# A change to a kernel

A Trainium2 kernel in raw Bass. Each change is traced through the code before it is run; then its result is given, and at the end why.

## The inputs

The reference program's inputs, by name, type and shape:

~~~text
L0_attn_x: float32 [16, 512, 256]
L0_attn_wq: float32 [256, 256]
L0_attn_bq: float32 [256]
L0_attn_wk: float32 [256, 256]
L0_attn_bk: float32 [256]
L0_attn_wv: float32 [256, 256]
L0_attn_bv: float32 [256]
L0_attn_wbeta: float32 [256, 16]
L0_attn_bbeta: float32 [16]
L0_attn_wo: float32 [256, 256]
L0_attn_bo: float32 [256]
L0_attn_w1: float32 [256, 1024]
L0_attn_b1: float32 [1024]
L0_attn_w2: float32 [1024, 256]
L0_attn_b2: float32 [256]
L0_attn_ln1_scale: float32 [256]
L0_attn_ln2_scale: float32 [256]
L0_ffn_weight: float32 [256, 256]
L0_ffn_disha: float32 [64, 256]
~~~

## The kernel

This version passes the check below. Parts that the changes do not touch are left out, as marked.

~~~python
from contextlib import ExitStack
import concourse.bass as bass
from concourse import mybir
F32 = mybir.dt.float32
F16 = mybir.dt.float16
ALU = mybir.AluOpType
ACT = mybir.ActivationFunctionType
P = 128
B, S, D, H, FF = 16, 512, 256, 16, 1024
E = D // H
C = 32
CHUNKS = S // C
G4 = 4
# ... lines 14 to 22 left out
RH = G4 // 2
# ... lines 24 to 27 left out
class Rota:
    def __init__(self, banks, filled, act_read, dve_read, phases, done):
# ... lines 30 to 33 left out
        for ph, fills in phases.items():
            counts = [[0, 0, 0] for _ in banks]
            for i, (name, kind) in enumerate(fills):
# ... lines 37 to 39 left out
                counts[b][1] += "A" in kind
# ... lines 41 to 43 left out
    def bank(self, name):
        return self.banks[self.at[name][1]]
    def count(self, name, which, p):
        ph, b, before, _, _ = self.at[name]
# ... lines 48 to 51 left out
    def on_free(self, name, p):
        _, b, _, last, _ = self.at[name]
        which = 1 if last[-1] == "A" else 2
# ... lines 55 to 67 left out
class Steps:
    def __init__(self):
        self.n = 0
    def one(self):
        self.n += 1
        return 1
def gated_delta_block(nc, A):
    x, out = A["L0_attn_x"], A["out"]
    ctx = ExitStack()
    with ctx:
        def sb(name, shape, dt=F32):
            return ctx.enter_context(nc.sbuf_tensor(name, shape, dt))
# ... lines 80 to 93 left out
        bias_in = sb("bias_in", [1, 2, D])
        bias_rows = sb("bias_rows", [1, 2, 2, D], F16)
        ones_row = sb("ones_row", [1, P], F16)
        wqkv = sb("wqkv", [P, 2, 3, KT, D], F16)
        wbeta = sb("wbeta", [P, 2, KT, P], F16)
        wo = sb("wo", [P, 2, KT, D], F16)
        w1 = sb("w1", [P, 2, KT, FF], F16)
        w2 = sb("w2", [P, 2, MT, D], F16)
        wffn = sb("wffn", [P, 2, KT, D], F16)
        xa = sb("xa", [P, G4, D])
# ... lines 104 to 138 left out
            blocks = flat[:, 0:HH * bw].rearrange("p (h z u n) -> p h z u n", h=HH, z=2, n=P)
            diag = flat[:, :].rearrange("p (h w) -> p h w", h=HH)[:, :, 0:bw].rearrange("p h (v n) -> p h v n", n=P)
            return flat, blocks, diag
# ... lines 142 to 148 stand in the diff
        hd = sb("hd", [P, 2, KT, B * C], F16)
        ge = sb("ge", [P, 2, 2, HN])
        gg = sb("gg", [P, 2, MT, HN], F16)
        mv2, sdy, rdy = sb("mv2", [P, G4, 2]), sb("sdy", [P, G4]), sb("rdy", [P, G4])
        bn6d = sb("bn6d", [P, G4, 6])
# ... lines 154 to 168 left out
        xd_loaded, lnx_ready, ssq_ready = sem("xd_loaded"), sem("lnx_ready"), sem("ssq_ready")
        sdr_ready, hs1_ready = sem("sdr_ready"), sem("hs1_ready")
        gl_ready, y_stats, sdy_ready = sem("gl_ready"), sem("y_stats"), sem("sdy_ready")
        hs2_ready, out_stored, xd_free = sem("hs2_ready"), sem("out_stored"), sem("xd_free")
        dve_step, pool_step = sem("dve_step"), sem("pool_step")
# ... lines 174 to 180 stand in the diff
        t_fills = [(f"TF{i}", "AV") for i in range(4)]
        d2_fills = [("w20", "V")] + [(f"w11{m}", "A") for m in range(4)] + [("w21", "V"), ("h20", "AV"), ("h21", "AV"),
                                                           ("ff0", "V"), ("ff1", "V")]
# ... lines 184 to 188 left out
        def before_cd(ph, c):
# ... lines 190 to 192 left out
            return [("D1", c + (ph == "D2")), ("T", min(t, CHUNKS) if type(t) is int else t), ("D2", c)]
        ra = rota("a", [ps[4], ps[5]], {"A": a_fills}, lambda ph, c: [("A", c)])
        rd = rota("d", [ps[6], ps[7]], {"D1": d1_fills, "T": t_fills, "D2": d2_fills}, before_cd)
        def tokens(ap, c, b):
            return ap.rearrange("(r b) t d -> b t r d", b=BG)[b, bass.ds(c * C, C), :, :]
        def mm3(out_, lh, rh, first, last=True, skip=False):
            passes = ((0, 0), (0, 1), (1, 0))
            for n, (a, b) in enumerate(passes):
                ins = nc.tensor.matmul(out_, lh(a), rh(b), start=first and n == 0,
                                       stop=last and n == 2, skip_group_check=skip)
# ... lines 203 to 206 left out
            return nc.tensor.matmul(out_[hp], in_, ident[hp, hp], start=True, stop=True)
        def sp_load_a(sp, c, first=False):
            if not first:
# ... lines 210 to 223 stand in the diff
            for h in range(2):
                n = f"hT{h}"
                pe.wait_ge(hs_ready, a * G4 + (h + 1) * RH)
                pe.wait_ge(*ra.on_free(n, a))
                for r in range(RH):
                    for t in range(KT):
                        s = (r * KT + t) * P
                        ins = nc.tensor.transpose(ra.bank(n)[:, s:s + P],
                                                  xa[:, h * RH + r, t * P:(t + 1) * P], ident[:, :])
# ... lines 233 to 245 left out
        def pe_beta(pe, a):
            pe.wait_ge(*ra.on_free("beta", a))
            for t in range(KT):
                ins = mm3(ra.bank("beta")[:, :], lambda z: wbeta[:, z, t, :], lambda z: hf[:, z, t, :],
                          t == 0, t == KT - 1)
            ins.then_inc(ra.filled("beta"), 1)
# ... lines 252 to 260 left out
        def pe_norms_back(pe, a):
            for g in range(KT):
                n = f"kr{g}"
                pe.wait_ge(rn_ready, a * KT + g + 1)
                pe.wait_ge(*ra.on_free(n, a))
                for r in range(G4):
                    ins = nc.tensor.transpose(ra.bank(n)[:, r * P:(r + 1) * P], ksq[:, g, r * P:(r + 1) * P],
                                              ident[:, :])
                ins.then_inc(ra.filled(n), 1)
        def pe_gram(pe, a, r):
            pe.wait_ge(kblk_ready, a * G4 + r + 1)
            for g in range(KT):
                n = f"G{r}{g}"
                pe.wait_ge(*ra.on_free(n, a))
                for b in range(BG):
                    u = g * BG + b
                    ins = mm3(ra.bank(n)[:, b * P:(b + 1) * P],
                              lambda z: kblk[:, z, u, :, :].rearrange("p q t -> p (q t)"),
                              lambda z: kqm[:, z, u, :, :, :].rearrange("p h a t -> p (h a t)"), True)
                ins.then_inc(ra.filled(n), 1)
# ... lines 281 to 321 left out
        def pe_u(pe, c, r):
# ... lines 323 to 334 left out
        def pe_s_and_o(pe, c, k, r):
# ... lines 336 to 355 left out
        def pe_out_proj(pe, d):
            for h in range(2):
                n = f"x1{h}"
                pe.wait_ge(o_ready, d * G4 + (h + 1) * RH)
                pe.wait_ge(*rd.on_free(n, d))
                for r in range(RH):
                    add_row(rd.bank(n)[:, r * D:(r + 1) * D], 0)
                    for t in range(KT):
                        ins = mm3(rd.bank(n)[:, r * D:(r + 1) * D], lambda z: of[:, z, h * RH + r, t, :],
                                  lambda z: wo[:, z, t, :], False, t == KT - 1)
                ins.then_inc(rd.filled(n), 1)
        def pe_turn_d(pe, d, tag, ready):
            for h in range(2):
                n = f"{tag}{h}"
                pe.wait_ge(ready, d * G4 + (h + 1) * RH)
                pe.wait_ge(*rd.on_free(n, d))
                for r in range(RH):
                    for t in range(KT):
                        s = (r * KT + t) * P
                        ins = nc.tensor.transpose(rd.bank(n)[:, s:s + P], x1[:, h * RH + r, t * P:(t + 1) * P],
                                                  ident[:, :])
                ins.then_inc(rd.filled(n), 1)
        def pe_w1(pe, d, h, fills):
            pe.wait_ge(*rd.on_dve(f"h1{h}", d))
# ... lines 380 to 388 left out
        def pe_w2(pe, d, h, r):
# ... lines 390 to 393 left out
            add_row(rd.bank(n)[:, r * D:(r + 1) * D], 1)
            for m in range(MT):
                ins = mm3(rd.bank(n)[:, r * D:(r + 1) * D], lambda z: gg[:, z, m, r * P:(r + 1) * P],
                          lambda z: w2[:, z, m, :], False, m == MT - 1)
            if r == RH - 1:
                ins.then_inc(rd.filled(n), 1)
        def pe_ffn(pe, d):
            for h in range(2):
                n = f"ff{h}"
                pe.wait_ge(*rd.on_dve(f"h2{h}", d))
                pe.wait_ge(*rd.on_free(n, d))
                for r in range(RH):
                    s = (h * RH + r) * P
                    for t in range(KT):
                        ins = mm3(rd.bank(n)[:, r * D:(r + 1) * D], lambda z: hd[:, z, t, s:s + P],
                                  lambda z: wffn[:, z, t, :], t == 0, t == KT - 1)
                ins.then_inc(rd.filled(n), 1)
        def pe_chunk(pe, c, k, t=True, a=True, d=True):
# ... lines 412 to 432 stand in the diff
            pe_ksqs(pe, c, k, 0)
            if d:
                pe_w2(pe, c - 1, 0, 0)
            pe_u(pe, c, 0)
            if d:
                pe_w2(pe, c - 1, 0, 1)
            pe_s_and_o(pe, c, k, 0)
            pe_ksqs(pe, c, k, 1)
            if d:
                pe_w1(pe, c - 1, 1, [0, 1])
            pe_u(pe, c, 1)
            if d:
                pe_w1(pe, c - 1, 1, [2, 3])
            pe_s_and_o(pe, c, k, 1)
# ... lines 447 to 449 left out
            pe_u(pe, c, 2)
            if d:
# ... lines 452 to 465 stand in the diff
            return tile[:, z, :, h * HN:(h + 1) * HN].rearrange("p t (r n) -> p t r n", r=RH)
        def act_norm1(act, a):
            act.wait_ge(stats_ready, a + 1)
            nc.scalar.activation(sd1[:, :], mv[:, :, 1], ACT.Sqrt, bias=eps_ln[:, 0:1]).then_inc(sd1_ready, 1)
# ... lines 470 to 478 left out
        def act_keys(act, a):
            act.wait_ge(kn_split, a)
            for g in range(KT):
                n = f"k{g}"
                bias = qkv_bias[:, 0, g:g + 1]
                act.wait_ge(*ra.on_filled(n, a))
                nc.scalar.activation(kraw[:, g, :], ra.bank(n)[:, :], ACT.Identity, bias=bias)
                nc.scalar.activation(ksq[:, g, :], ra.bank(n)[:, :], ACT.Square,
                                     bias=bias).then_inc(ra.act_read(n), 1)
        def act_queries(act, a, k):
            for g in range(KT):
                n = f"q{g}"
                act.wait_ge(*ra.on_filled(n, a))
                nc.scalar.activation(kq[:, 0, k, 1, g, :], ra.bank(n)[:, :], ACT.Identity,
                                     bias=qkv_bias[:, 1, g:g + 1]).then_inc(ra.act_read(n), 1)
# ... lines 494 to 498 left out
        def act_values(act, a, k):
            for g in range(KT):
                n = f"v{g}"
                act.wait_ge(*ra.on_filled(n, a))
                nc.scalar.activation(vf[:, k, g, :], ra.bank(n)[:, :], ACT.Identity,
                                     bias=qkv_bias[:, 2, g:g + 1]).then_inc(ra.act_read(n), 1)
        def act_beta(act, a):
            act.wait_ge(*ra.on_filled("beta", a))
            act.wait_ge(beta_ready, a)
            nc.scalar.activation(beta_f[:, :], ra.bank("beta")[:, :], ACT.Tanh, bias=beta_bias[:, 0:1],
                                 scale=0.5).then_inc(ra.act_read("beta"), 1)
        def act_keys_high(act, a, k):
            for g in range(KT):
                act.wait_ge(*ra.on_dve(f"kr{g}", a))
                nc.scalar.activation(kq[:, 0, k, 0, g, :], kraw[:, g, :], ACT.Copy).then_inc(knhi_ready, 1)
        def act_gram(act, a, r):
            for g in range(KT):
                n = f"G{r}{g}"
                act.wait_ge(*ra.on_filled(n, a))
                src = ra.bank(n)[:, :].rearrange("p (b h s) -> p b h s", b=BG, h=HH)[:, :, :, 0:C]
                dst = gram.rearrange("p (b g h) i -> p b g h i", b=B, g=KT)
                nc.scalar.activation(dst[:, r * BG:(r + 1) * BG, g, :, :], src,
                                     ACT.Copy).then_inc(ra.act_read(n), 1)
        def act_p_high(act, a, k, r):
            act.wait_ge(*ra.on_dve(f"G{r}0", a))
            act.wait_ge(*ra.on_dve(f"G{r}1", a))
            nc.scalar.activation(p_part(0, k, r), ptmp[:, :, :, :], ACT.Copy).then_inc(phi_ready, 1)
# ... lines 526 to 537 left out
        def act_state(act, c):
            act.wait_ge(ds_done, c * G4)
            nc.scalar.activation(st[:, 0, :], state[:, :], ACT.Copy).then_inc(sh_ready, 1)
# ... lines 541 to 547 left out
        def act_t_blocks(act, c, r):
            act.wait_ge(u_filled, c * G4 + r)
            if r == 0:
                act.wait_ge(*rd.on_act("TF3", c))
            for q in range(Q4):
                ins = nc.scalar.activation(tblk[:, 0, :, q, :], tt[:, 0, r * UN:(r + 1) * UN, :], ACT.Copy,
                                           scale=quad_col[:, q:q + 1])
            ins.then_inc(thi_ready, 1)
# ... lines 556 to 558 left out
        def act_u(act, c, r):
            act.wait_ge(u_filled, c * G4 + r + 1)
            nc.scalar.activation(uc[:, r % 2, 0, :], ubank[:, 0:UN * E], ACT.Copy).then_inc(uh_ready, 1)
        def act_o(act, c, r, d):
            act.wait_ge(o_filled, c * G4 + r + 1)
            if d:
                act.wait_ge(*rd.on_filled(f"x1{r // RH}", c - 1))
            src = xbank[r % 2][:, :].rearrange("p (b g s) -> p g b s", b=BG, g=KT)[:, :, :, C:2 * C]
            dst = of[:, 0, r, :, :].rearrange("p g (b t) -> p g b t", b=BG)
            nc.scalar.activation(dst, src, ACT.Copy).then_inc(oh_ready, 1)
# ... lines 569 to 575 stand in the diff
            for r in range(G4):
                act.wait_ge(*rd.on_dve(f"x1{r // RH}", d))
                nc.scalar.activation(ge[:, r // 2, r % 2, :], x1[:, r, :], ACT.Square,
                                     accum_out=ssq[:, r:r + 1]).then_inc(ssq_ready, 1)
            act.wait_ge(ssq_ready, (d + 1) * G4)
            nc.scalar.activation(sdr[:, :], ssq[:, :], ACT.Sqrt, bias=eps_rms[:, 0:1],
                                 scale=1.0 / D).then_inc(sdr_ready, 1)
        def act_turned_d(act, d, tag):
            for h in range(2):
                n = f"{tag}{h}"
                act.wait_ge(*rd.on_filled(n, d))
                nc.scalar.activation(col_halves(hd, 0, h), row_halves(rd.bank(n)),
                                     ACT.Copy).then_inc(rd.act_read(n), 1)
        def act_gelu(act, d, h, fills):
            for m2 in fills:
# ... lines 591 to 594 left out
                for j in range(2):
                    m = m2 * 2 + j
                    nc.scalar.activation(ge[:, m2 % 2, j, :], rd.bank(n)[:, j * HN:(j + 1) * HN],
                                         ACT.Gelu_apprx_tanh, bias=b1_cols[:, m:m + 1])
                    ins = nc.scalar.activation(gg[:, 0, m, :], rd.bank(n)[:, j * HN:(j + 1) * HN],
                                               ACT.Gelu_apprx_tanh, bias=b1_cols[:, m:m + 1])
                ins.then_inc(rd.act_read(n), 1)
        def act_norm_y(act, d):
# ... lines 603 to 630 stand in the diff
            act_t_blocks(act, c, 0)
            act_r(act, c, 0)
            act_u(act, c, 0)
            act_t_blocks(act, c, 1)
            act_o(act, c, 0, d)
            act_r(act, c, 1)
            if d:
                act_gelu(act, c - 1, 1, [0, 1])
            act_u(act, c, 1)
            act_t_blocks(act, c, 2)
            if d:
# ... lines 642 to 662 stand in the diff
            V.tensor_copy(rsd[:, k, :], rstd[:, :])
            V.scalar_tensor_tensor(out=nmr[:, k, :], in0=mv[:, :, 0], scalar=-1.0, in1=rstd[:, :],
                                   op0=ALU.mult, op1=ALU.mult).then_inc(dve_step, own.one())
            dve.wait_ge(dve_step, own.n)
        def dve_norm1(dve, a):
            dve.wait_ge(x_loaded, a * (16 * BG) + 16 * BG)
            for r in range(G4):
                V.bn_stats(bn6[:, r, :], xa[:, r, :]).then_inc(dve_step, own.one())
# ... lines 671 to 674 left out
        def dve_norm2(dve, a):
            dve.wait_ge(sd1_ready, a + 1)
            V.reciprocal(rstd[:, :], sd1[:, :]).then_inc(dve_step, own.one())
            dve.wait_ge(dve_step, own.n)
            V.tensor_tensor(ms[:, :], mv[:, :, 1], rstd[:, :], ALU.mult).then_inc(dve_step, own.one())
            dve.wait_ge(dve_step, own.n)
            V.tensor_tensor(ms[:, :], ms[:, :], rstd[:, :], ALU.mult).then_inc(dve_step, own.one())
            dve.wait_ge(dve_step, own.n)
            V.tensor_scalar(ms[:, :], ms[:, :], EPS_RMS, None, ALU.add).then_inc(ms_ready, 1)
        def dve_norm3(dve, a):
            dve.wait_ge(sd2_ready, a + 1)
            V.reciprocal(rr[:, :], sd2[:, :]).then_inc(dve_step, own.one())
            dve.wait_ge(dve_step, own.n)
            V.tensor_tensor(rr[:, :], rr[:, :], rstd[:, :], ALU.mult).then_inc(dve_step, own.one())
            dve.wait_ge(dve_step, own.n)
            for r in range(G4):
                V.tensor_scalar(xa[:, r, :], xa[:, r, :], mv[:, r, 0:1], rr[:, r:r + 1],
                                ALU.subtract, ALU.mult).then_inc(hs_ready, 1)
# ... lines 693 to 698 left out
        def dve_queries(dve, a, k):
            for g in range(KT):
                n = f"q{g}"
                dve.wait_ge(*ra.on_act(n, a))
                V.scalar_tensor_tensor(out=kq[:, 1, k, 1, g, :], in0=ra.bank(n)[:, :],
                                       scalar=qkv_bias[:, 1, g:g + 1], in1=kq[:, 0, k, 1, g, :],
                                       op0=ALU.add, op1=ALU.subtract).then_inc(ra.dve_read(n), 1)
        def dve_norms(dve, a):
            for g in range(KT):
                dve.wait_ge(*ra.on_act(f"ks{g}", a))
            V.tensor_scalar(sdk[:, :, :], sdk[:, :, :], EPS_K, None, ALU.add).then_inc(dve_step, own.one())
            dve.wait_ge(dve_step, own.n)
            V.reciprocal(rnk[:, :, :], sdk[:, :, :]).then_inc(dve_step, own.one())
            dve.wait_ge(dve_step, own.n)
            for g in range(KT):
                dst = ksq[:, g, :].rearrange("p (h e) -> p h e", e=E)
                V.tensor_copy(dst, rnk[:, g, :].unsqueeze(2).to_broadcast([P, G4 * 8, E])).then_inc(rn_ready, 1)
        def dve_beta(dve, a):
            dve.wait_ge(*ra.on_act("beta", a))
            V.tensor_scalar(beta_f[:, :], beta_f[:, :], 0.5, 0.5, ALU.mult, ALU.add).then_inc(dve_step, own.one())
            dve.wait_ge(dve_step, own.n)
            V.transpose(beta_t[:, :, :].rearrange("p b t -> p (b t)"), beta_f[:, :]).then_inc(dve_step, own.one())
            dve.wait_ge(dve_step, own.n)
            V.tensor_copy(beta_j[:, :].rearrange("p (b g) -> p b g", g=KT * HH),
                          beta_t[:, :, 0:KT * HH]).then_inc(beta_ready, 1)
        def dve_keys(dve, a):
            for g in range(KT):
                n = f"kr{g}"
                dve.wait_ge(*ra.on_filled(n, a))
                V.tensor_tensor(kraw[:, g, :], kraw[:, g, :], ra.bank(n)[:, :], ALU.mult).then_inc(ra.dve_read(n), 1)
        def dve_keys_low(dve, a, k):
            dve.wait_ge(knhi_ready, a * KT + KT)
            V.tensor_tensor(kq[:, 1, k, 0, :, :], kraw[:, :, :], kq[:, 0, k, 0, :, :],
                            ALU.subtract).then_inc(kn_split, 1)
            dve.wait_ge(kn_split, a + 1)
        def dve_key_blocks(dve, a, k, r, first=False):
# ... lines 735 to 746 left out
        def dve_p_mask(dve, a, r):
            dve.wait_ge(p_ready, a * G4 + r)
            for g in range(KT):
                n = f"G{r}{g}"
                dve.wait_ge(*ra.on_act(n, a))
                src = ra.bank(n)[:, :].rearrange("p (u s) -> p u s", s=2 * C)[:, :, C:2 * C]
                V.tensor_tensor(ptmp[:, g, :, :], src, causal[:, :].unsqueeze(1).to_broadcast([P, BG * HH, C]),
                                ALU.mult).then_inc(ra.dve_read(n), 1)
        def dve_p_low(dve, a, k, r):
            dve.wait_ge(phi_ready, a * G4 + r + 1)
            V.tensor_tensor(p_part(1, k, r), ptmp[:, :, :, :], p_part(0, k, r), ALU.subtract).then_inc(p_ready, 1)
        def dve_state(dve, c):
            dve.wait_ge(sh_ready, c + 1)
            V.tensor_tensor(st[:, 1, :], state[:, :], st[:, 0, :], ALU.subtract).then_inc(dve_step, own.one())
# ... lines 761 to 786 left out
        def dve_r(dve, c, k, r):
# ... lines 788 to 790 left out
            V.tensor_tensor(rf[:, :, :].rearrange("p (b g) t -> p b g t", b=BG), val, src,
                            ALU.subtract).then_inc(dve_step, own.one())
# ... lines 793 to 799 left out
        def dve_kj(dve, c, k, r):
            dve.wait_ge(ds_done, c * G4 + r)
            for z in range(2):
                V.transpose(kj[:, z, :, :].rearrange("p (g b) t -> p g (b t)", g=KT),
                            kq[:, z, k, 0, :, r * P:(r + 1) * P]).then_inc(dve_step, own.one())
# ... lines 805 to 809 left out
        def dve_u(dve, c, r):
            dve.wait_ge(uh_ready, c * G4 + r + 1)
            V.tensor_tensor(uc[:, r % 2, 1, :], ubank[:, 0:UN * E], uc[:, r % 2, 0, :],
                            ALU.subtract).then_inc(dve_step, own.one())
            dve.wait_ge(o_filled, c * G4 + r)
            dve.wait_ge(dve_step, own.n)
            src = uc[:, r % 2, :, :].rearrange("p z (u h d) -> p h (z u) d", h=HH, d=E)
            for q in range(Q4):
                ins = V.tensor_scalar(ub_diag[:, :, :, q * C:q * C + E], src, quad_col[:, q:q + 1], None, ALU.mult)
            ins.then_inc(ublk_ready, 1)
# ... lines 820 to 824 left out
        def dve_x1(dve, d):
            dve.wait_ge(lnx_ready, d + 1)
            for h in range(2):
                n = f"x1{h}"
                dve.wait_ge(*rd.on_filled(n, d))
# ... lines 830 to 839 stand in the diff
        def dve_turned_d(dve, d, tag):
            for h in range(2):
                n = f"{tag}{h}"
                dve.wait_ge(*rd.on_act(n, d))
                V.tensor_tensor(col_halves(hd, 1, h), row_halves(rd.bank(n)), col_halves(hd, 0, h),
                                ALU.subtract).then_inc(rd.dve_read(n), 1)
        def dve_gelu(dve, d, h, fills):
            for m2 in fills:
                dve.wait_ge(*rd.on_act(f"w1{h}{m2}", d))
# ... lines 849 to 881 stand in the diff
            dve_norm2(dve, a)
            dve_norm3(dve, a)
            dve_keep_norm(dve, k)
            dve_turned(dve, a)
            dve_queries(dve, a, k)
            dve_norms(dve, a)
            dve_beta(dve, a)
            dve_keys(dve, a)
            dve_keys_low(dve, a, k)
            for r in range(G4):
                dve_key_blocks(dve, a, k, r, first)
                dve_p_mask(dve, a, r)
# ... lines 894 to 930 stand in the diff
            dve_r_low(dve, c, 0)
            dve_s_blocks(dve, c, 1)
# ... lines 933 to 939 stand in the diff
            dve_r_low(dve, c, 1)
            dve_s_blocks(dve, c, 2)
            if d:
                dve_gelu(dve, l, 1, [0, 1])
            dve_u(dve, c, 1)
            dve_t_blocks(dve, c, 2)
            if d:
                dve_gelu(dve, l, 1, [2, 3])
# ... lines 948 to 950 left out
            dve_r_low(dve, c, 2)
            dve_s_blocks(dve, c, 3)
# ... lines 953 to 980 stand in the diff
                pool.wait_ge(*rd.on_filled("TF2", a - 1))
                pool.wait_ge(*rd.on_filled("TF3", a - 1))
# ... lines 983 to 986 left out
            g.tensor_tensor(al[:, :, :, :], al[:, :, :, :], beta_i.unsqueeze(3).to_broadcast([P, C, Q2, C]),
                            ALU.mult).then_inc(pool_step, pown.one())
            g.memset(tl[:, :, :, :].rearrange("p i q m -> p (i q m)"), 0.0).then_inc(pool_step, pown.one())
# ... lines 990 to 994 left out
            ins.then_inc(pool_step, pown.one())
            pool.wait_ge(pool_step, pown.n)
            for j in range(C - 1):
# ... lines 998 to 1000 left out
                g.tensor_tensor(tmp, al[:, j + 1:C, :, j:j + 1].to_broadcast(shape),
                                tl[:, j:j + 1, :, 0:cols].to_broadcast(shape), ALU.mult).then_inc(pool_step, pown.one())
                pool.wait_ge(pool_step, pown.n)
                dst = tl[:, j + 1:C, :, 0:cols]
                last = g.tensor_tensor(dst, dst, tmp, ALU.subtract)
                if j == C - 2:
                    last.then_inc(inv_ready, 1)
                else:
                    last.then_inc(pool_step, pown.one())
# ... lines 1010 to 1012 left out
        w2_in = stage_a[:, KT * FF:KT * FF + MT * D].rearrange("p (t n) -> p t n", t=MT)
        sq_in = stage_t[:, 0:6 * KT * D].rearrange("p (w t n) -> p w t n", w=6, t=KT)
        dish = stage_t[:, 3072:3072 + D]
# ... lines 1016 to 1019 left out
        loads = [(w1_in, rows(A["L0_attn_w1"])), (w2_in, rows(A["L0_attn_w2"])),
                 (sq_in[:, 0], rows(A["L0_attn_wk"])), (sq_in[:, 1], rows(A["L0_attn_wq"])),
                 (sq_in[:, 2], rows(A["L0_attn_wv"])), (sq_in[:, 3], rows(A["L0_attn_wo"])),
                 (sq_in[:, 4], rows(A["L0_ffn_weight"])), (wb_in, rows(A["L0_attn_wbeta"])),
                 (dish[0:R64, :], A["L0_ffn_disha"]), (dish[R64:P, :], A["L0_ffn_disha"]),
                 (ln_cols[:, 0, :], A["L0_attn_ln1_scale"].rearrange("(t p) -> p t", p=P)),
                 (ln_cols[:, 1, :], A["L0_attn_ln2_scale"].rearrange("(t p) -> p t", p=P)),
                 (b1_cols[:, :], A["L0_attn_b1"].rearrange("(t p) -> p t", p=P)),
                 (bias_in[:, 0, :], A["L0_attn_bo"].rearrange("(a n) -> a n", a=1)),
                 (bias_in[:, 1, :], A["L0_attn_b2"].rearrange("(a n) -> a n", a=1))]
        for i, w in enumerate(("bk", "bq", "bv")):
            loads.append((qkv_bias[:, i, :], A[f"L0_attn_{w}"].rearrange("(t p) -> p t", p=P)))
        bb = A["L0_attn_bbeta"].rearrange("(g q h a) -> g q h a", g=KT, q=Q4, a=1)
# ... lines 1033 to 1035 left out
        def _(sp):
            for dst, src in loads:
                sp.dma_start(dst, src, allow_slow_non_contiguous=True).then_inc(w_loaded, 16)
            sp.wait_ge(setup_pool, 1)
            for dst, src in late:
# ... lines 1041 to 1057 stand in the diff
            g.memset(beta_bias[:, :], 0.0).then_inc(setup_pool, 1)
            for t in (ident, quad_col, head_col, causal):
                t2 = t[:, :] if len(t.shape) == 2 else t[:, :, :]
# ... lines 1061 to 1065 left out
            ins.then_inc(pool_step, pown.one())
            pool.wait_ge(pool_step, pown.n)
            g.affine_select(out=ident[:, :], in_=ident[:, :], compare_op=ALU.not_equal, fill=1.0, base=0,
                                 pattern=[[-1, P]], channel_multiplier=1).then_inc(pool_step, pown.one())
            pool.wait_ge(pool_step, pown.n)
            hc = head_col[:, :, :].rearrange("p q h -> p (q h)")
            g.affine_select(out=hc, in_=hc, compare_op=ALU.is_ge, fill=0.0, base=0,
                                 pattern=[[-E, 8]], channel_multiplier=1).then_inc(pool_step, pown.one())
            pool.wait_ge(pool_step, pown.n)
            g.affine_select(out=hc, in_=hc, compare_op=ALU.is_ge, fill=0.0, base=E - 1,
                                 pattern=[[E, 8]], channel_multiplier=-1).then_inc(pool_step, pown.one())
            pool.wait_ge(pool_step, pown.n)
            g.affine_select(out=quad_col[:, :], in_=quad_col[:, :], compare_op=ALU.is_ge, fill=0.0, base=0,
                                 pattern=[[-C, Q4]], channel_multiplier=1).then_inc(pool_step, pown.one())
            pool.wait_ge(pool_step, pown.n)
            g.affine_select(out=quad_col[:, :], in_=quad_col[:, :], compare_op=ALU.is_ge, fill=0.0,
                                 base=C - 1, pattern=[[C, Q4]], channel_multiplier=-1).then_inc(pool_step, pown.one())
            pool.wait_ge(pool_step, pown.n)
            for q in range(Q4):
                c = causal[q * C:(q + 1) * C, :]
                g.affine_select(out=c, in_=c, compare_op=ALU.is_ge, fill=0.0, base=0,
                                     pattern=[[1, C]], channel_multiplier=-1).then_inc(pool_step, pown.one())
                pool.wait_ge(pool_step, pown.n)
            g.tensor_tensor(par_col[:, :], head_col[:, 0, :], head_col[:, 1, :], ALU.add).then_inc(pool_step, pown.one())
            for q in range(2, Q4):
                pool.wait_ge(pool_step, pown.n)
                g.tensor_tensor(par_col[:, :], par_col[:, :], head_col[:, q, :],
                                ALU.add).then_inc(pool_step, pown.one())
# ... lines 1094 to 1107 left out
            with pool.Fori(1, CHUNKS // 2) as p:
# ... lines 1109 to 1114 left out
        def _(act):
# ... lines 1116 to 1130 left out
            act_values(act, 0, 0)
            act_beta(act, 0)
            act_keys_high(act, 0, 0)
            for r in range(G4):
                act_gram(act, 0, r)
                act_p_high(act, 0, 0, r)
# ... lines 1137 to 1141 left out
            with act.Fori(1, CHUNKS // 2 - 1) as p:
                act_chunk(act, p * 2 - 1, 1)
                act_chunk(act, p * 2, 0)
            act_chunk(act, CHUNKS - 3, 1)
            act_chunk(act, CHUNKS - 2, 0, t=False)
            act_chunk(act, CHUNKS - 1, 1, t=False, a=False)
            last = CHUNKS - 1
            act_layer_norm(act, last, 1)
            act_squares(act, last)
            act_turned_d(act, last, "h1")
            act_gelu(act, last, 0, range(4))
            act_gelu(act, last, 1, range(4))
            act_norm_y(act, last)
            act_turned_d(act, last, "h2")
        @block.tensor
        def _(pe):
# ... lines 1158 to 1166 left out
            pe.wait_ge(setup_dve, 3)
            pe_turn(pe, 0)
            pe_project(pe, 0, "k")
# ... lines 1170 to 1177 stand in the diff
            pe_turn(pe, 1)
            pe_chunk(pe, 0, 0, d=False)
            with pe.Fori(1, CHUNKS // 2 - 1) as p:
                pe_chunk(pe, p * 2 - 1, 1)
                pe_chunk(pe, p * 2, 0)
            pe_chunk(pe, CHUNKS - 3, 1)
            pe_chunk(pe, CHUNKS - 2, 0, t=False)
            pe_chunk(pe, CHUNKS - 1, 1, t=False, a=False)
            last = CHUNKS - 1
            pe_out_proj(pe, last)
            pe_turn_d(pe, last, "h1", hs1_ready)
            for h in range(2):
                pe_w1(pe, last, h, range(4))
                pe_w2(pe, last, h, 0)
                pe_w2(pe, last, h, 1)
            pe_turn_d(pe, last, "h2", hs2_ready)
            pe_ffn(pe, last)
        @block.vector
        def _(dve):
# ... lines 1197 to 1199 left out
            V.memset(wb_pad.rearrange("p t h -> p (t h)"), 0.0).then_inc(dve_step, own.one())
# ... lines 1201 to 1212 left out
            for t in range(KT):
                ins = V.tensor_tensor(sq_in[:, 5, t, :], ps[4][:, t * D:(t + 1) * D], dish, ALU.add)
# ... lines 1215 to 1226 left out
            dve_norm2(dve, 1)
            dve_norm3(dve, 1)
# ... lines 1229 to 1233 left out
            with dve.Fori(1, CHUNKS // 2 - 1) as p:
# ... lines 1235 to 1238 left out
                own.n = 0
            dve_chunk(dve, CHUNKS - 3, 1)
            dve_chunk(dve, CHUNKS - 2, 0, t=False)
# ... lines 1242 to 1257 stand in the diff
def kernel(**inputs):
    import numpy as _np
# ... lines 1260 to 1272 left out
~~~

## The check

Each version is built for the chip and then run in the instruction-level simulator with its race detector on. The run must end, and the outputs must be finite and agree with the reference within bounds. A version can fail by a data race, a semaphore race, a deadlock, NaN or inf, wrong values, a read of memory that it has not written, or a refusal by the build. The simulator fills memory that was never written with NaN and refuses most reads of bytes that still belong to an earlier tile.

## Change 1, to the kernel above

~~~diff
--- before.py
+++ after.py
@@ -142,7 +142,7 @@
         kjb_flat, kjb, kjb_diag = head_blocks("kjb")
         ub_flat, ub, ub_diag = head_blocks("ub")
         of = sb("of", [P, 2, G4, KT, P], F16)
-        xd = sb("xd", [P, G4, D])
+        xd = sb("xd", [P, 2, G4, D])
         rsd, nmr = sb("rsd", [P, 2, G4]), sb("nmr", [P, 2, G4])
         x1 = sb("x1", [P, G4, D])
         ssq, sdr, rdr = sb("ssq", [P, G4]), sb("sdr", [P, G4]), sb("rdr", [P, G4])
@@ -174,7 +174,7 @@
         pe_passed = sem("pe_passed")
         own, pown = Steps(), Steps()
         a_fills = [("hT0", "AV"), ("hT1", "AV"), ("k0", "A"), ("k1", "A"), ("q0", "AV"), ("q1", "AV"),
-                   ("ks0", "A"), ("ks1", "A"), ("v0", "A"), ("v1", "A"), ("beta", "A"), ("kr0", "V"), ("kr1", "V")]
+                   ("ks0", "A"), ("ks1", "A"), ("v0", "A"), ("v1", "A"), ("kr0", "V"), ("kr1", "V"), ("beta", "A")]
         a_fills += [(f"G{r}{g}", "AV") for r in range(G4) for g in range(KT)]
         a_fills += [(f"LA{i}", "A") for i in range(4)] + [("LB", "A")]
         d1_fills = [("x10", "V"), ("x11", "V"), ("h10", "AV"), ("h11", "AV")] + [(f"w10{m}", "A") for m in range(4)]
@@ -210,14 +210,14 @@
                 sp.wait_ge(*ra.on_filled("hT1", c - 1))
             for b in range(BG):
                 sp.dma_start(xa[b * C:(b + 1) * C, :, :], tokens(x, c, b)).then_inc(x_loaded, 16)
-        def sp_load_d(sp, d):
+        def sp_load_d(sp, d, k):
             for b in range(BG):
-                sp.dma_start(xd[b * C:(b + 1) * C, :, :], tokens(x, d, b)).then_inc(xd_loaded, 16)
-        def sp_store(sp, d):
+                sp.dma_start(xd[b * C:(b + 1) * C, k, :, :], tokens(x, d, b)).then_inc(xd_loaded, 16)
+        def sp_store(sp, d, k):
             sp.wait_ge(*rd.on_dve("ff0", d))
             sp.wait_ge(*rd.on_dve("ff1", d))
             for b in range(BG):
-                sp.dma_start(tokens(out, d, b), xd[b * C:(b + 1) * C, :, :]).then_inc(out_stored, 16)
+                sp.dma_start(tokens(out, d, b), xd[b * C:(b + 1) * C, k, :, :]).then_inc(out_stored, 16)
             sp.wait_ge(out_stored, d * (16 * BG) + 16 * BG)
             sp.sem_inc(xd_free, 1)
         def pe_turn(pe, a):
@@ -412,21 +412,26 @@
             if a:
                 pe_project(pe, c + 1, "k")
                 pe_project(pe, c + 1, "q")
-            if d:
-                pe_out_proj(pe, c - 1)
-            if a:
                 pe_norms(pe, c + 1)
                 pe_project(pe, c + 1, "v")
+                pe_norms_back(pe, c + 1)
                 pe_beta(pe, c + 1)
             if d:
+                pe_out_proj(pe, c - 1)
+            if a:
+                pe_gram(pe, c + 1, 0)
+                pe_gram(pe, c + 1, 1)
+            if d:
                 pe_turn_d(pe, c - 1, "h1", hs1_ready)
-            if a:
-                pe_norms_back(pe, c + 1)
-            for r in range(G4):
-                if a:
-                    pe_gram(pe, c + 1, r)
-                if d:
-                    pe_w1(pe, c - 1, 0, [r])
+                pe_w1(pe, c - 1, 0, [0])
+            if a:
+                pe_gram(pe, c + 1, 2)
+            if d:
+                pe_w1(pe, c - 1, 0, [1])
+            if a:
+                pe_gram(pe, c + 1, 3)
+            if d:
+                pe_w1(pe, c - 1, 0, [2, 3])
             if a:
                 pe_lanes(pe, c + 1)
             pe_t(pe, c)
@@ -452,14 +457,14 @@
                 pe_w2(pe, c - 1, 1, 1)
             pe_s_and_o(pe, c, k, 2)
             pe_ksqs(pe, c, k, 3)
-            if d:
-                pe_turn_d(pe, c - 1, "h2", hs2_ready)
-            pe_u(pe, c, 3)
             if t:
                 pe_turn(pe, c + 2)
+            pe_u(pe, c, 3)
+            if d:
+                pe_turn_d(pe, c - 1, "h2", hs2_ready)
+            pe_s_and_o(pe, c, k, 3)
             if d:
                 pe_ffn(pe, c - 1)
-            pe_s_and_o(pe, c, k, 3)
         def row_halves(bank):
             return bank[:, :].rearrange("p (r t n) -> p t r n", r=RH, t=KT)
         def col_halves(tile, z, h):
@@ -569,7 +574,7 @@
         def act_layer_norm(act, d, k):
             act.wait_ge(xd_loaded, d * (16 * BG) + 16 * BG)
             for r in range(G4):
-                ins = nc.scalar.activation(x1[:, r, :], xd[:, r, :], ACT.Identity, bias=nmr[:, k, r:r + 1],
+                ins = nc.scalar.activation(x1[:, r, :], xd[:, k, r, :], ACT.Identity, bias=nmr[:, k, r:r + 1],
                                            scale=rsd[:, k, r:r + 1])
             ins.then_inc(lnx_ready, 1)
         def act_squares(act, d):
@@ -603,28 +608,38 @@
             act.wait_ge(y_stats, d + 1)
             nc.scalar.activation(sdy[:, :], mv2[:, :, 1], ACT.Sqrt, bias=eps_ln[:, 0:1]).then_inc(sdy_ready, 1)
         def act_chunk(act, c, k, t=True, a=True, d=True):
-            act_state(act, c)
+            if d:
+                act_layer_norm(act, c - 1, 1 - k)
             if a:
                 act_keys(act, c + 1)
                 act_queries(act, c + 1, 1 - k)
                 act_norms(act, c + 1)
-            if d:
-                act_layer_norm(act, c - 1, 1 - k)
+                act_values(act, c + 1, 1 - k)
+                act_keys_high(act, c + 1, 1 - k)
+            if d:
                 act_squares(act, c - 1)
             if a:
-                act_values(act, c + 1, 1 - k)
                 act_beta(act, c + 1)
+                act_gram(act, c + 1, 0)
+                act_p_high(act, c + 1, 1 - k, 0)
+                act_gram(act, c + 1, 1)
             if d:
                 act_turned_d(act, c - 1, "h1")
             if a:
-                act_keys_high(act, c + 1, 1 - k)
-            for r in range(G4):
-                if a:
-                    act_gram(act, c + 1, r)
-                if d:
-                    act_gelu(act, c - 1, 0, [r])
-                if a:
-                    act_p_high(act, c + 1, 1 - k, r)
+                act_p_high(act, c + 1, 1 - k, 1)
+            if d:
+                act_gelu(act, c - 1, 0, [0])
+            if a:
+                act_gram(act, c + 1, 2)
+                act_p_high(act, c + 1, 1 - k, 2)
+            if d:
+                act_gelu(act, c - 1, 0, [1])
+            if a:
+                act_gram(act, c + 1, 3)
+                act_p_high(act, c + 1, 1 - k, 3)
+            if d:
+                act_gelu(act, c - 1, 0, [2, 3])
+            act_state(act, c)
             if a:
                 act_lanes(act, c + 1)
             act_t(act, c)
@@ -642,21 +657,21 @@
                 act_gelu(act, c - 1, 1, [2, 3])
             act_o(act, c, 1, d)
             act_r(act, c, 2)
-            act_u(act, c, 2)
-            act_t_blocks(act, c, 3)
             if t:
                 act_norm1(act, c + 2)
-            if d:
-                act_norm_y(act, c - 1)
+            act_u(act, c, 2)
             if t:
                 act_norm2(act, c + 2)
+            act_t_blocks(act, c, 3)
+            if d:
+                act_norm_y(act, c - 1)
             act_o(act, c, 2, d)
             act_r(act, c, 3)
-            if d:
-                act_turned_d(act, c - 1, "h2")
-            act_u(act, c, 3)
             if t:
                 act_turned(act, c + 2)
+            act_u(act, c, 3)
+            if d:
+                act_turned_d(act, c - 1, "h2")
             act_o(act, c, 3, d)
         V = nc.vector
         def dve_keep_norm(dve, k):
@@ -830,10 +845,10 @@
                 rs = slice(h * RH, (h + 1) * RH)
                 V.tensor_tensor(x1[:, rs, :], rd.bank(n)[:, :].rearrange("p (r d) -> p r d", r=RH), x1[:, rs, :],
                                 ALU.add).then_inc(rd.dve_read(n), 1)
-        def dve_rms(dve, d):
+        def dve_rms(dve, d, k):
             dve.wait_ge(sdr_ready, d + 1)
             V.reciprocal(rdr[:, :], sdr[:, :]).then_inc(dve_step, own.one())
-            V.tensor_tensor(xd[:, :, :], xd[:, :, :], x1[:, :, :], ALU.add).then_inc(dve_step, own.one())
+            V.tensor_tensor(xd[:, k, :, :], xd[:, k, :, :], x1[:, :, :], ALU.add).then_inc(dve_step, own.one())
             dve.wait_ge(dve_step, own.n)
             for r in range(G4):
                 V.tensor_scalar(x1[:, r, :], x1[:, r, :], rdr[:, r:r + 1], None, ALU.mult).then_inc(hs1_ready, 1)
@@ -849,33 +864,33 @@
                 ms2 = slice(m2 * 2, m2 * 2 + 2)
                 V.tensor_tensor(gg[:, 1, ms2, :], ge[:, m2 % 2, :, :], gg[:, 0, ms2, :],
                                 ALU.subtract).then_inc(gl_ready, 1)
-        def dve_y(dve, d, h):
+        def dve_y(dve, d, k, h):
             n = f"w2{h}"
             dve.wait_ge(*rd.on_filled(n, d))
             rs = slice(h * RH, (h + 1) * RH)
-            V.tensor_tensor(xd[:, rs, :], rd.bank(n)[:, :].rearrange("p (r d) -> p r d", r=RH), xd[:, rs, :],
+            V.tensor_tensor(xd[:, k, rs, :], rd.bank(n)[:, :].rearrange("p (r d) -> p r d", r=RH), xd[:, k, rs, :],
                             ALU.add).then_inc(rd.dve_read(n), 1)
             dve.wait_ge(*rd.on_dve(n, d))
             for r in range(h * RH, (h + 1) * RH):
-                V.bn_stats(bn6d[:, r, :], xd[:, r, :]).then_inc(dve_step, own.one())
+                V.bn_stats(bn6d[:, r, :], xd[:, k, r, :]).then_inc(dve_step, own.one())
         def dve_y_stats(dve, d):
             dve.wait_ge(dve_step, own.n)
             for r in range(G4):
                 ins = V.bn_aggr(mv2[:, r, :], bn6d[:, r, :])
             ins.then_inc(y_stats, 1)
-        def dve_y_norm(dve, d):
+        def dve_y_norm(dve, d, k):
             dve.wait_ge(sdy_ready, d + 1)
             V.reciprocal(rdy[:, :], sdy[:, :]).then_inc(dve_step, own.one())
             dve.wait_ge(dve_step, own.n)
             for r in range(G4):
-                V.tensor_scalar(x1[:, r, :], xd[:, r, :], mv2[:, r, 0:1], rdy[:, r:r + 1],
+                V.tensor_scalar(x1[:, r, :], xd[:, k, r, :], mv2[:, r, 0:1], rdy[:, r:r + 1],
                                 ALU.subtract, ALU.mult).then_inc(hs2_ready, 1)
-        def dve_out(dve, d):
+        def dve_out(dve, d, k):
             for h in range(2):
                 n = f"ff{h}"
                 dve.wait_ge(*rd.on_filled(n, d))
                 rs = slice(h * RH, (h + 1) * RH)
-                V.tensor_tensor(xd[:, rs, :], rd.bank(n)[:, :].rearrange("p (r d) -> p r d", r=RH), xd[:, rs, :],
+                V.tensor_tensor(xd[:, k, rs, :], rd.bank(n)[:, :].rearrange("p (r d) -> p r d", r=RH), xd[:, k, rs, :],
                                 ALU.add).then_inc(rd.dve_read(n), 1)
         def dve_a(dve, a, k, first=False):
             dve_norm1(dve, a)
@@ -894,37 +909,47 @@
                 dve_p_low(dve, a, k, r)
         def dve_chunk(dve, c, k, t=True, a=True, d=True):
             n, l = c + 1, c - 1
+            if a:
+                dve_queries(dve, n, 1 - k)
+                dve_norms(dve, n)
+                dve_keys(dve, n)
+                dve_keys_low(dve, n, 1 - k)
+                dve_key_blocks(dve, n, 1 - k, 0)
+            if d:
+                dve_x1(dve, l)
+            if a:
+                if d:
+                    dve.wait_ge(lnx_ready, l + 1)
+                dve_keep_norm(dve, 1 - k)
+                dve_beta(dve, n)
+                dve_key_blocks(dve, n, 1 - k, 1)
+                dve_p_mask(dve, n, 0)
+            if d:
+                dve_rms(dve, l, 1 - k)
+            if a:
+                dve_p_low(dve, n, 1 - k, 0)
+                dve_key_blocks(dve, n, 1 - k, 2)
+                dve_p_mask(dve, n, 1)
+            if d:
+                dve_turned_d(dve, l, "h1")
+            if a:
+                dve_p_low(dve, n, 1 - k, 1)
+                dve_key_blocks(dve, n, 1 - k, 3)
+                dve_p_mask(dve, n, 2)
+            if d:
+                dve_gelu(dve, l, 0, [0])
+            if a:
+                dve_p_low(dve, n, 1 - k, 2)
+                dve_p_mask(dve, n, 3)
+            if d:
+                dve_gelu(dve, l, 0, [1])
+            if a:
+                dve_p_low(dve, n, 1 - k, 3)
+            if d:
+                dve_gelu(dve, l, 0, [2, 3])
             dve_state(dve, c)
             dve_s_blocks(dve, c, 0)
             dve_kj(dve, c, k, 0)
-            if a:
-                dve_queries(dve, n, 1 - k)
-            if d:
-                dve_x1(dve, l)
-            if a:
-                dve_norms(dve, n)
-                if d:
-                    dve.wait_ge(lnx_ready, l + 1)
-                dve_keep_norm(dve, 1 - k)
-            if d:
-                dve_rms(dve, l)
-            if a:
-                dve_keys(dve, n)
-                dve_beta(dve, n)
-            if d:
-                dve_turned_d(dve, l, "h1")
-            if a:
-                dve_keys_low(dve, n, 1 - k)
-                dve_key_blocks(dve, n, 1 - k, 0)
-            for r in range(G4):
-                if a:
-                    if r + 1 < G4:
-                        dve_key_blocks(dve, n, 1 - k, r + 1)
-                    dve_p_mask(dve, n, r)
-                if d:
-                    dve_gelu(dve, l, 0, [r])
-                if a:
-                    dve_p_low(dve, n, 1 - k, r)
             dve_t(dve, c)
             dve_t_blocks(dve, c, 0)
             dve_r(dve, c, k, 0)
@@ -933,7 +958,7 @@
             dve_u(dve, c, 0)
             dve_t_blocks(dve, c, 1)
             if d:
-                dve_y(dve, l, 0)
+                dve_y(dve, l, 1 - k, 0)
             dve_kj(dve, c, k, 1)
             dve_o(dve, c, 0)
             dve_r(dve, c, k, 1)
@@ -953,28 +978,28 @@
             if t:
                 dve_norm1(dve, c + 2)
             dve_u(dve, c, 2)
+            if t:
+                dve_norm2(dve, c + 2)
             dve_t_blocks(dve, c, 3)
             if d:
-                dve_y(dve, l, 1)
+                dve_y(dve, l, 1 - k, 1)
                 dve_y_stats(dve, l)
             if t:
-                dve_norm2(dve, c + 2)
+                dve_norm3(dve, c + 2)
             dve_kj(dve, c, k, 3)
             if d:
-                dve_y_norm(dve, l)
-            if t:
-                dve_norm3(dve, c + 2)
+                dve_y_norm(dve, l, 1 - k)
             dve_o(dve, c, 2)
             dve_r(dve, c, k, 3)
             dve_r_low(dve, c, 3)
-            if d:
-                dve_turned_d(dve, l, "h2")
-            dve_u(dve, c, 3)
             if t:
                 dve_turned(dve, c + 2)
-            if d:
-                dve_out(dve, l)
+            dve_u(dve, c, 3)
+            if d:
+                dve_turned_d(dve, l, "h2")
             dve_o(dve, c, 3)
+            if d:
+                dve_out(dve, l, 1 - k)
         def pool_inverse(pool, a, first=False):
             g = nc.gpsimd
             if not first:
@@ -1041,17 +1066,19 @@
                 sp.dma_start(dst, src).then_inc(w_loaded, 16)
             sp_load_a(sp, 0, True)
             sp_load_a(sp, 1)
+            sp_load_d(sp, 0, 0)
             sp_load_a(sp, 2)
             with sp.Fori(1, CHUNKS // 2 - 1) as p:
-                for c in (p * 2 - 1, p * 2):
-                    sp_load_d(sp, c - 1)
+                for c, k in ((p * 2 - 1, 1), (p * 2, 0)):
+                    sp_load_d(sp, c, k)
                     sp_load_a(sp, c + 2)
-                    sp_store(sp, c - 1)
+                    sp_store(sp, c - 1, 1 - k)
             for c in range(CHUNKS - 3, CHUNKS + 1):
-                sp_load_d(sp, c - 1)
+                if c < CHUNKS:
+                    sp_load_d(sp, c, c % 2)
                 if c + 2 < CHUNKS:
                     sp_load_a(sp, c + 2)
-                sp_store(sp, c - 1)
+                sp_store(sp, c - 1, 1 - c % 2)
         @block.gpsimd
         def _(pool):
             g = nc.gpsimd
@@ -1170,8 +1197,8 @@
             pe_project(pe, 0, "q")
             pe_norms(pe, 0)
             pe_project(pe, 0, "v")
+            pe_norms_back(pe, 0)
             pe_beta(pe, 0)
-            pe_norms_back(pe, 0)
             for r in range(G4):
                 pe_gram(pe, 0, r)
             pe_lanes(pe, 0)
@@ -1242,16 +1269,16 @@
             dve_chunk(dve, CHUNKS - 1, 1, t=False, a=False)
             last = CHUNKS - 1
             dve_x1(dve, last)
-            dve_rms(dve, last)
+            dve_rms(dve, last, 1)
             dve_turned_d(dve, last, "h1")
             dve_gelu(dve, last, 0, range(4))
-            dve_y(dve, last, 0)
+            dve_y(dve, last, 1, 0)
             dve_gelu(dve, last, 1, range(4))
-            dve_y(dve, last, 1)
+            dve_y(dve, last, 1, 1)
             dve_y_stats(dve, last)
-            dve_y_norm(dve, last)
+            dve_y_norm(dve, last, 1)
             dve_turned_d(dve, last, "h2")
-            dve_out(dve, last)
+            dve_out(dve, last, 1)
 _INS = ['L0_attn_x', 'L0_attn_wq', 'L0_attn_bq', 'L0_attn_wk', 'L0_attn_bk', 'L0_attn_wv', 'L0_attn_bv',
         'L0_attn_wbeta', 'L0_attn_bbeta', 'L0_attn_wo', 'L0_attn_bo', 'L0_attn_w1', 'L0_attn_b1', 'L0_attn_w2',
         'L0_attn_b2', 'L0_attn_ln1_scale', 'L0_attn_ln2_scale', 'L0_ffn_weight', 'L0_ffn_disha']
~~~

### Trace

1. Hunks in order.
- `xd` gains a slot axis of 2 (4 KiB more per partition).
- `a_fills`: "beta" moves behind "kr0", "kr1".
- `sp_load_d`, `sp_store` take a slot `k`; semaphores `xd_loaded`, `out_stored`, `xd_free`.
- `pe_chunk`: norms_back, beta and grams move forward of out_proj, h1 and w1; `pe_turn` goes before `pe_u(3)`, h2 before `pe_s_and_o(3)`, ffn after it.
- `act_layer_norm` reads `xd[:, k, r, :]`.
- `act_chunk`, `dve_chunk` are reordered alike; `dve_rms`, `dve_y`, `dve_y_norm`, `dve_out` take `k`.
- SP program: load 0 in the prologue, load `c` (not `c-1`) in trip `c`, store `c-1`.
- Prologue on PE swaps beta and norms_back; the DVE tail passes slot 1.

2. Slots of `xd`. Trip c=1 loads chunk 1 into slot 1 and stores chunk 0 from slot 0; c=2 loads chunk 2 into slot 0 and stores chunk 1 from slot 1. The load of chunk 2 follows `sp.wait_ge(out_stored, ...)` of store 0, so slot 0 has been drained. Last trips: c=15 loads slot 1 and stores 14 from slot 0; c=16 loads nothing and stores 15 from slot 1. Compute in chunk c uses `1 - k` for chunk c-1; the tail passes 1 for chunk 15. The indices agree, and the 3-D slices keep their shapes.

3. Rota order in A. With two banks, kr0 is fill 10, kr1 11, beta 12, G00 13. PE issues turn, k, q, ks, v, `pe_norms_back`, `pe_beta`, gram, in chunk and prologue. This matches the list. kr0 needs `rn_ready` from `dve_norms`, which needs ACT's ks reads; ACT does keys, queries, norms, values before `act_keys_high`. beta waits for kr0's reader, `dve_keys`, which DVE issues before `dve_beta`. No cycle.

4. Is there a cycle between ACT, DVE and PE in the middle part? ACT: layer_norm, ..., keys_high, squares, beta, gram 0, p_high 0, gram 1, h1. DVE: keys_low, blocks 0, x1, keep_norm, beta, blocks 1, p_mask 0, rms, p_low 0, blocks 2, p_mask 1, h1. PE: beta, out_proj, gram 0, gram 1, h1. squares needs x1, which needs out_proj and `lnx_ready`, both issued earlier. rms needs sdr, which ACT gives before beta. gram 1 needs p_mask 0 to free banks, and DVE reaches it after gram 0. h1 needs `hs1_ready` from rms. Everything flows forward on the printed lines.

5. The tail of a chunk. PE: ksqs 3, turn(c+2), u 3, h2, s_and_o 3, ffn. ACT: r 3, turned, u 3, h2, o 3. DVE: r 3, turned, u 3, h2, o 3, out. norm2 on DVE stands after u 2, as on ACT, and norm3 waits for `sd2_ready` issued earlier by ACT. Same order on all three, so no lock.

6. `x1` rewritten by `act_layer_norm` at the head of chunk c. Its last reader is PE's h2 transpose of c-2; ACT's preceding `act_turned_d(..., "h2")` waited for both h2 fills at the end of chunk c-1. Closed. `nmr` slot 1-k is rewritten by `dve_keep_norm(dve, 1 - k)` only after `dve.wait_ge(lnx_ready, l + 1)`. Closed as well.

7. `xd_loaded`. Increments: four DMAs of 16 per load (`16 * BG`, BG = P/C = 4, so 64). The wait is `act.wait_ge(xd_loaded, d * (16 * BG) + 16 * BG)`: 64 for chunk 0, 128 for chunk 1. Can load 1 be in flight while load 0 is? SP issues load 0, then `sp_load_a(sp, 2)`, whose wait is `ra.on_filled("hT1", 1)`, PE's transposes of chunk 1. These depend on `x_loaded` and `hs_ready`, and not on `xd_loaded`. Then trip c=1 issues load 1 at once. Nothing has waited for load 0: the consumer, `act_layer_norm(act, 0, 0)`, is in ACT's chunk 1, and no SP wait between the two loads depends on it.

8. Values. Before load 0 has all landed, say three of its four DMAs are complete (48). Early increments of the fourth and of load 1's DMAs add 16 more, and the count is 64. If ACT had reached its wait by then, it would pass and read `xd[:, 0, r, :]` while one DMA's 32 partitions are still being written. The Trainium skill's DMA page states that completion is not FIFO per issuing engine, and that two DMAs in flight sharing one semaphore let a threshold be met by the later one's early increments. Being on the same SP queue does not by itself order the increments of the two loads.

9. A middle trip, c=5. Load 5 is issued, then `sp_load_a(sp, 7)` waits for hT1 of 6, then store 4 waits for ff0/ff1 of 4, computed in chunk 5. The wait for load 5, value 384, is in ACT's chunk 6. Trip 6 then issues load 6 with no wait on `xd_loaded` for load 5 before it on SP. So SP issues each load without a wait on `xd_loaded`.

10. Before the change, load d was followed by store d on SP, whose wait on `ff0` of d descends from ACT's layer norm of d, so load d+1 was never issued before load d was waited for. That chain is gone; the second slot removed the data need for it but kept the one semaphore. `x_loaded` still has its chain through hT1.

11. Space: `xd` adds 4 KiB per partition; the total cannot be formed from the printed lines.

12. Weighing. The reorderings and slot indices hold on the printed lines. The shared `xd_loaded` with loads 0 and 1 outstanding lets different increments bring the count to 64, the value of chunk 0's wait. A race detector that tracks order through semaphores is likely to report it as a semaphore race; an early read of `xd` would be the data race behind it. The forecast is a semaphore race.

Verdict before the run: it fails with a semaphore race (chance of passing: 10 in 100).

### Result

The version deadlocked.

~~~text
DeadlockException: Deadlock detected!
simulate(): machine quiescent with 29 timeline(s) still parked — deadlock:
  core 0 I-1006: parked on SemWait { wait: SyncWait { sync_type: semaphore, id: 148, ant_name: Some("a_filled0"), wait_mode: sem_ge_imm, wait_value: Some(7), wait_reg: None }, receive_overhead_ns: 4 }
  core 0 I-11000: parked on SemWait { wait: SyncWait { sync_type: semaphore, id: 150, ant_name: Some("a_act_read0"), wait_mode: sem_ge_imm, wait_value: Some(6), wait_reg: None }, receive_overhead_ns: 7 }
  core 0 I-2602: parked on SemWait { wait: SyncWait { sync_type: semaphore, id: 152, ant_name: Some("a_dve_read0"), wait_mode: sem_ge_imm, wait_value: Some(3), wait_reg: None }, receive_overhead_ns: 29 }
[cut]
~~~

## Trying a fix

The message is cut, but its three waits fit one prologue cycle. With beta behind kr0 and two alternating banks, `a_filled0` 7 is beta's fill, `a_act_read0` 6 its ACT read, `a_dve_read0` 3 kr0's DVE read. `pe_beta(pe, 0)` waits for kr0's read by `dve_keys`; `dve_a` still calls `dve_beta` first, which waits for `act_beta`, which waits for PE's fill. The moved `a_fills` entry set this off; `dve_chunk` was reordered, `dve_a` was not. Step 3 saw only the chunk. `dve_keys` must precede `dve_beta`; undoing the list would undo the change. Besides the deadlock there is the doubt of steps 7 to 10: loads 0 and 1 can be outstanding together on `xd_loaded`. A wait for the earlier loads' increments before each load orders them while keeping both slots.

~~~diff
--- before.py
+++ after.py
@@ -212,4 +212,5 @@
                 sp.dma_start(xa[b * C:(b + 1) * C, :, :], tokens(x, c, b)).then_inc(x_loaded, 16)
         def sp_load_d(sp, d, k):
+            sp.wait_ge(xd_loaded, d * (16 * BG))
             for b in range(BG):
                 sp.dma_start(xd[b * C:(b + 1) * C, k, :, :], tokens(x, d, b)).then_inc(xd_loaded, 16)
@@ -901,6 +902,6 @@
             dve_queries(dve, a, k)
             dve_norms(dve, a)
+            dve_keys(dve, a)
             dve_beta(dve, a)
-            dve_keys(dve, a)
             dve_keys_low(dve, a, k)
             for r in range(G4):
~~~

DVE reads kr0 before it waits for beta, so PE can fill beta, ACT can read it, and `act_keys_high` follows before `dve_keys_low`. The wait in `sp_load_d` needs only DMAs already issued; it is for 0 at the first load and adds no cycle. No memory is added. The remaining risk lies in the large reordering: ACT and DVE now start the next chunk's work before `act_state`, and a race over buffers handled in left-out lines may show. Chance of passing: 77 in 100.

The patched version passed the check.

The pass confirms that the prologue runs to its end with `dve_keys` first. The wait in `sp_load_d` is not proven needed by this run; it keeps both slots but gives up the overlap of loads 0 and 1. "Step 3 saw only the chunk" is too strong: that step names "chunk and prologue" for PE. "Undoing the list would undo the change" is too strong as well: with PE's order and ACT's order of beta put back, it would take back the move of beta, and not the second slot of `xd`. The alternation of banks and the prologue's call of `dve_a` stand in left-out lines; the counts 7, 6 and 3 of the message fit both. The patched version was not run on a chip.

## Why change 1 failed

A bank's readers must be called in an order that its fills allow, on every engine and in every copy of the sequence; the rule comes from the code. Before the change "beta" preceded "kr0", so `dve_a` was right. A chip would hang too: the Trainium skill's debugging page lists unsatisfiable semaphore waits. For a shared count, ordering the later increments after the wait or after the increments it counted is enough.

The trace in hindsight. Step 3 went wrong. It says "beta waits for kr0's reader, `dve_keys`, which DVE issues before `dve_beta`" and "No cycle". That holds in `dve_chunk`, but the printed `dve_a` contradicts it, and the step had checked the prologue's order only on PE. Step 4 walked only the chunk. Step 12's "The reorderings and slot indices hold on the printed lines" inherits the error for the reorderings; the slot indices do hold. Step 1 also overstates one move: in `pe_chunk` all four grams still follow `pe_out_proj`, as step 4 lists for grams 0 and 1.

Of steps 7 to 10 the printed lines support this much: on SP no wait between load 0 and load 1 descends from load 0, and the Trainium skill's DMA page warns of such a shared semaphore. The semaphore race was wrong as a forecast of the first failure, since the prologue deadlocks. No run showed it as a failure. The counts 64 and 384 recount correctly.

To carry over. When a change reorders the fills of rotating PSUM banks, compare the new order with every caller that reads them, the prologue copy included, and not only with the loop body that was edited alongside.
